# A change to a kernel

A Trainium2 kernel in raw Bass. Each change is traced through the code before it is run; then its result is given, and at the end why.

## The inputs

From the reference program:

~~~python
kernel_name = 'mk_macaron_d1_jaxref_r4_1f1334'
~~~

The reference program's inputs, by name, type and shape:

~~~text
L0_attn_x: float32 [8, 1024, 256]
L0_attn_Wa: float32 [256, 64]
L0_attn_ba: float32 [64]
L0_attn_Wb: float32 [256, 64]
L0_attn_bb: float32 [64]
L0_attn_Wc: float32 [256, 64]
L0_attn_bc: float32 [64]
L0_attn_Wd: float32 [256, 256]
L0_attn_bd: float32 [256]
L0_attn_Wy: float32 [64, 256]
L0_attn_by: float32 [256]
L0_ffn_ln_gamma: float32 [256]
L0_ffn_ln_beta: float32 [256]
L0_ffn_fc1_q: int32 [256, 1024]
L0_ffn_fc1_scales: float32 [2, 1024]
L0_ffn_fc1_bias: float32 [1024]
L0_ffn_fc2_q: int32 [1024, 256]
L0_ffn_fc2_scales: float32 [8, 256]
L0_ffn_fc2_bias: float32 [256]
~~~

## The kernel

This version passes the check below. Parts that the changes do not touch are left out, as marked.

~~~python
from contextlib import ExitStack
import concourse.bass as bass
from concourse import mybir
ALU = mybir.AluOpType
ACT = mybir.ActivationFunctionType
AX = mybir.AxisListType
F32 = mybir.dt.float32
F32R = mybir.dt.float32r
I32 = mybir.dt.int32
P = 128
TILE = 512
SUB = TILE // P
LAG = 4
WIDE = 4096.0
EPS = 1e-5
ZERO_POINT = 128.0
def macaron_kernel(nc, x, wa, ba, wb, bb, wc, bc, wd, bd, wy, by, gamma, beta,
                   q1, s1, b1, q2, s2, b2, out):
    B, S, D = x.shape
    N = wa.shape[1]
    F = q1.shape[1]
    NT = B * S // TILE
    KC = D // P
    FC = F // P
    PAIRS = (NT - 6) // 2
    NATIVE = 2
    SPLIT = FC - NATIVE
    SUMS = SPLIT + 1
    BANKS = (((1, 1, 2, 1, 0, 2, 1, 0), (0, 0, 0, 2, 1, 0, 2, 1)),
             ((2, 2, 1, 2, 0, 1, 2, 0), (0, 0, 0, 1, 2, 0, 1, 2)))
# ... lines 31 to 40 stand in the diff
    assert s1.shape[0] == KC and s2.shape[0] == FC
    x_view = x.rearrange("b s d -> (b s) d").rearrange("(t a p) d -> p t a d", p=P, a=SUB)
    out_view = out.rearrange("b s d -> (b s) d").rearrange("(t a p) d -> p t a d", p=P, a=SUB)
    R_S1, R_B1 = 0, KC * FC
    R_S2 = R_B1 + FC
    R_B2 = R_S2 + FC * KC
    R_GAMMA = R_B2 + KC
    R_BETA = R_GAMMA + KC
    R_AB = R_BETA + KC
    R_C = R_AB + 1
    ROWS = R_C + 1
    with ExitStack() as ctx:
        def sb(name, shape, dt=F32):
            return ctx.enter_context(nc.sbuf_tensor(name, shape, dt))
        def sem(name):
            return ctx.enter_context(nc.semaphore(name))
        resid = sb("resid", [P, NT, SUB, D])
        q1_int = sb("q1_int", [P, KC, F], I32)
        q2_int = sb("q2_int", [P, FC, D], I32)
        q1_sb = sb("q1_sb", [P, KC, F], F32R)
        q1_low = sb("q1_low", [P, KC, F], F32R)
# ... lines 62 to 68 stand in the diff
        wc_parts = sb("wc_parts", [P, KC, 2, N], F32R)
        wy_hi = sb("wy_hi", [P, D], F32R)
        wy_lo = sb("wy_lo", [P, D], F32R)
        bias_parts = sb("bias_parts", [P, 2, D], F32R)
        ones = sb("ones", [P, P], F32R)
        rows = sb("rows", [ROWS, P])
        cols = sb("cols", [P, ROWS])
        ident = sb("ident", [P, P])
# ... lines 77 to 81 left out
        rstd = sb("rstd", [P, 2, SUB])
        shift = sb("shift", [P, 2, SUB])
# ... lines 84 to 86 left out
        xhat = sb("xhat", [P, SUB, D])
# ... lines 88 to 97 left out
        s2_wide = z_acc[:, 0, :, :].rearrange("p k n -> p (k n)")[:, 0:NATIVE * D].rearrange(
            "p (g d) -> p g d", g=NATIVE)
        assert FC * D == 2 * KC * TILE
        xn = q2_int[:, :, :].bitcast(F32).rearrange("p g d -> p (g d)")\
            .rearrange("p (b k n) -> p b k n", b=2, k=KC)
        xn_hi, xn_lo = h_hi, h_lo
        a_sb, b_sb, c_sb = u_sb[0:N, :, :], y_sb[0:N, 0:2, :], g_full[0:N, :, :]
        drive, state = y_sb[0:N, 2:4, :], z_acc[0:N, 0, :, :]
# ... lines 106 to 115 stand in the diff
        ps_tr2 = ps_z[:, 2, :]
        back_banks = (ps_tr[:, :], ps_fc1[:, 0, 0, :])
        ps_ab = ps_z[:, 0, :]
# ... lines 119 to 129 stand in the diff
        rows_turned = sem("rows_turned")
        cols_ready = sem("cols_ready")
        q1_ready = sem("q1_ready")
        q2_ready = sem("q2_ready")
        s2_loaded = sem("s2_loaded")
        w2_int_ready = sem("w2_int_ready")
        w2_ready = sem("w2_ready")
        largest_found = sem("largest_found")
        largest_turned = sem("largest_turned")
# ... lines 139 to 141 left out
        raw_zero = sem("raw_zero")
        mixer_rounded = sem("mixer_rounded")
        mixer_ready = sem("mixer_ready")
        stored = sem("stored")
        stats_done = sem("stats_done")
        aggr_done = sem("aggr_done")
        terms_ready = sem("terms_ready")
# ... lines 149 to 154 stand in the diff
        h_hi_ready = sem("h_hi_ready")
        h_ready = sem("h_ready")
        fc1_done = sem("fc1_done")
# ... lines 158 to 164 left out
        ffn_added = sem("ffn_added")
# ... lines 166 to 168 left out
        b_ready = sem("b_ready")
        c_part_ready = sem("c_part_ready")
        c_sum_ready = sem("c_sum_ready")
# ... lines 172 to 179 left out
        mix_added = sem("mix_added")
        def col(r):
            return cols[:, r:r + 1]
        def wait(eng, signal, count):
            if type(count) is not int or count > 0:
                eng.wait_ge(signal, count)
# ... lines 186 to 193 left out
        def slot_free(step, g):
            return 2 * step - (6 if g - 4 >= NATIVE else 2 * (FC - SPLIT) + 6)
        def bank_of(g, n, par):
            return ps_z[:, BANKS[par][n][g], :]
        def filled_before(bank, g, n, ff, par):
            here = [(j, m) for j in range(FC) for m in range(KC)]
            before = here[:here.index((g, n))] if g < FC else here
            for back, uses, p in ((0, before, par), (1, here, 1 - par)):
# ... lines 202 to 208 stand in the diff
            with eng.Fori(0, PAIRS) as i:
                tile(2 * i + 2, 0, 2, 3)
                tile(2 * i + 3, 1, 2, 3)
            for behind in (3, 2, 1, 0):
                tile(NT - 1 - behind, 1 - behind % 2, 2, behind)
        def each_tile(tile):
            for t in range(NT):
                tile(t, t % 2, min(t, 2), min(NT - 1 - t, 3))
# ... lines 217 to 236 stand in the diff
            for at in (0, N):
                sp.dma_start(wy_raw[at:at + N, :], wy).then_inc(mixer_loaded, 16)
            for at in (0, 32):
                for i, v in enumerate((by, bd)):
                    bias = v.rearrange("(a b n) -> a b n", a=1, b=1).broadcast_to([1, 2, D])
# ... lines 242 to 259 stand in the diff
            nc.gpsimd.memset(ident[:, :], 0.0).then_inc(ident_zero, 1)
            pool.wait_ge(ident_zero, 1)
            nc.gpsimd.affine_select(out=ident[:, :], in_=ident[:, :], compare_op=ALU.not_equal, fill=1.0,
                                    base=0, pattern=[[-1, P]], channel_multiplier=1).then_inc(consts_ready, 1)
# ... lines 264 to 270 stand in the diff
            def rsqrt(ln, twice):
                pool.wait_ge(aggr_done, ln + 1)
                wait(pool, xhat_ready, ln)
                n = 2 if twice else 1
                if twice:
                    nc.gpsimd.tensor_scalar(var_terms[:, 0, :], mean_var[:, :, 1], 1.0 + EPS, EPS * EPS,
                                            ALU.mult, ALU.add)
                    nc.gpsimd.tensor_scalar(var_terms[:, 1, :], mean_var[:, :, 1], 4.0, 4.0 * EPS,
                                            ALU.mult, ALU.add)
                else:
                    nc.gpsimd.tensor_scalar(var_terms[:, 0, :], mean_var[:, :, 1], 1.0, EPS, ALU.mult, ALU.add)
                nc.gpsimd.tensor_scalar(neg_mean[:, :], mean_var[:, :, 0], -1.0, 0.0, ALU.mult,
                                        ALU.add).then_inc(terms_ready, 1)
                pool.wait_ge(terms_ready, ln + 1)
                nc.gpsimd.tensor_tensor(rstd[:, 0:n, :], var_terms[:, 0:n, :], minus_half[:, 0:n, :],
                                        ALU.pow).then_inc(rstd_ready, 1)
                pool.wait_ge(rstd_ready, ln + 1)
                if twice:
                    nc.gpsimd.tensor_scalar(res_scale[:, :], rstd[:, 1, :], 1.0, 1.0, ALU.mult, ALU.add)
                means = neg_mean[:, :].rearrange("p (o a) -> p o a", o=1).broadcast_to([P, n, SUB])
                nc.gpsimd.tensor_tensor(shift[:, 0:n, :], rstd[:, 0:n, :], means, ALU.mult).then_inc(shift_ready, 1)
            def normalise(ln, t, blocks=range(SUB)):
                if blocks[0] == 0:
                    pool.wait_ge(shift_ready, ln + 1)
                    wait(pool, turned, 2 * ln)
# ... lines 296 to 306 stand in the diff
                if blocks[-1] == SUB - 1:
                    last.then_inc(resid_scaled, 1)
            def h_low(ln, ff, par, c):
                pool.wait_ge(h_hi_ready, 2 * ff + (c + 1))
                wait(pool, fc1_done, FC * ff - FC)
                nc.gpsimd.tensor_tensor(h_lo[:, par, c, :], h_full[:, c, :], h_hi[:, par, c, :].bitcast(F32),
                                        ALU.subtract).then_inc(h_ready, 1)
# ... lines 314 to 321 left out
            def xn_low(t, par, c):
                pool.wait_ge(turned_out, 2 * t + (2 * NT + c + 1))
                nc.gpsimd.tensor_tensor(xn_lo[:, par, c, :], xn[:, par, c, :], xn_hi[:, par, c, :].bitcast(F32),
                                        ALU.subtract).then_inc(xn_ready, 1)
            def cs_low(t, par):
# ... lines 327 to 333 left out
                nc.gpsimd.tensor_tensor(cs_parts[N:2 * N, par, :], cs_full, cs_parts[0:N, par, :].bitcast(F32),
                                        ALU.subtract).then_inc(cs_lo_ready, 1)
                pool.wait_ge(cs_lo_ready, t + 1)
# ... lines 337 to 368 stand in the diff
                                            ALU.mult).then_inc(w2_ready, 1)
                each_tile(tile)
                g_low(ff0 + NT - 1, FC - 1, 1)
            feed_forward(0, 0)
# ... lines 373 to 380 stand in the diff
                    else:
                        h_low(2 * NT, NT, 0, c)
                if behind == 1:
                    residual(t + (NT + 2), 0)
            each_tile(mixer_tile)
            cs_low(NT - 1, 1)
# ... lines 387 to 403 stand in the diff
                    act.wait_ge(turned, 2 * ln + (c + 1))
                    wait(act, h_ready, 2 * ff + (c - 1))
                    nc.scalar.activation(h_full[:, c, :], bank[:, :], ACT.Identity, bias=col(R_BETA + c),
                                         scale=col(R_GAMMA + c)).then_inc(turned_out, 1)
                if 1 in outs:
# ... lines 409 to 414 stand in the diff
                nc.scalar.activation(u_sb[:, f % 2, :], ps_fc1[:, f % 2, 0, :], ACT.Identity,
                                     bias=col(R_B1 + f), scale=col(R_S1 + f)).then_inc(u_ready, 1)
            def first_sum(ff, par):
                for n in range(KC):
                    act.wait_ge(fc2_done, 2 * (FC * ff + (NATIVE - 1)) + (n + 1))
                    wait(act, back_done, 2 * ff - 2)
                    nc.scalar.activation(z_acc[:, par, n, :], bank_of(NATIVE - 1, n, par), ACT.Identity,
                                         bias=col(R_B2 + n)).then_inc(z_added[n], 1)
# ... lines 423 to 434 left out
            def turn_out(t, par, c, outs=(0, 1), bank=ps_tr):
                if 0 in outs:
                    act.wait_ge(turned, 2 * t + (2 * NT + c + 1))
                    nc.scalar.activation(xn[:, par, c, :], bank[:, :], ACT.Copy)
                if 1 in outs:
                    if type(t) is int and t < 2:
                        act.wait_ge(fc1_done, FC * (NT - 1 + t))
                    nc.scalar.activation(xn_hi[:, par, c, :], bank[:, :], ACT.Copy).then_inc(turned_out, 1)
            def feed_forward(ff0, ln0):
                def tile(t, par, before, behind):
                    ff, ln = t + ff0, t + ln0
                    for f in range(FC):
                        first_group(FC * ff + f, f)
                        if f >= 1:
# ... lines 449 to 455 stand in the diff
                                affine(ln + 1, ff + 1, 1 - par, c, (rounded,))
                            elif ff0 == 0:
                                turn_out(0, 0, c, (rounded,))
# ... lines 459 to 468 stand in the diff
            def mixer_tile(t, par, before, behind):
                act.wait_ge(ab_done, t + 1)
                nc.scalar.activation(a_sb[:, par, :], ps_ab[0:N, :], ACT.Sigmoid,
                                     bias=cols[0:N, R_AB:R_AB + 1]).then_inc(a_ready, 1)
                nc.scalar.activation(b_sb[:, par, :], ps_ab[N:2 * N, :], ACT.Identity,
                                     bias=cols[N:2 * N, R_AB:R_AB + 1]).then_inc(b_ready, 1)
                act.wait_ge(c_done, t + 1)
                nc.scalar.activation(c_part, ps_c[N:2 * N, :], ACT.Identity,
                                     bias=cols[N:2 * N, R_C:R_C + 1]).then_inc(c_part_ready, 1)
                for c in range(KC) if before else ():
                    if behind:
                        turn_out(t + 1, 1 - par, c, bank=(ps_tr, ps_tr2)[c])
                    else:
# ... lines 482 to 500 stand in the diff
            feed_forward(NT, 2 * NT)
        @block.vector
        def _(dve):
            def statistics(t, blocks=range(SUB)):
                for a in blocks:
                    last = nc.vector.bn_stats(stats[:, a, :], resid[:, t, a, :])
                if blocks[-1] == SUB - 1:
                    last.then_inc(stats_done, 1)
            def variance(ln):
                dve.wait_ge(stats_done, ln + 1)
                wait(dve, terms_ready, ln)
# ... lines 512 to 528 left out
            def add_ffn(ff, t, half, bank=back_banks[0]):
# ... lines 530 to 532 left out
                nc.vector.scalar_tensor_tensor(out=part, in0=bank.rearrange("p (a d) -> p a d", a=2),
                                               scalar=0.25, in1=part, op0=ALU.mult,
                                               op1=ALU.add).then_inc(ffn_added, 1)
            def feed_forward(ff0, ln0):
                def tile(t, par, before, behind):
                    ff, ln = t + ff0, t + ln0
                    for f in range(FC):
                        here = f >= LAG
                        group = (ff if here else ff - 1, (f - LAG) % FC, par if here else 1 - par)
                        if before or here:
                            add_group(*group, range(1))
# ... lines 544 to 555 stand in the diff
                            variance(ln0 + 2)
                        if (behind >= 3 or ff0 == 0) and f in STATISTICS_AT:
                            if behind >= 3 and ff0 == 0 and f == STATISTICS_AT[0]:
                                dve.wait_ge(x_loaded[1 - par], 8 * t + (32 if par == 0 else 40))
                            statistics(t + 3 if behind >= 3 else 2 - behind, halves[STATISTICS_AT.index(f)])
                            if f == STATISTICS_AT[1]:
                                variance(ln + 3)
# ... lines 563 to 573 stand in the diff
                    variance(ln0 + 1)
                over_tiles(dve, tile)
                end = ff0 + NT
                for f in range(LAG):
# ... lines 578 to 618 stand in the diff
                        nc.vector.tensor_scalar(whole.bitcast(F32), whole, -ZERO_POINT, None,
                                                ALU.add).then_inc(wide_full, 1)
                        dve.wait_ge(wide_full, i + 1)
                        nc.vector.tensor_tensor(low, whole.bitcast(F32), high.bitcast(F32),
                                                ALU.subtract).then_inc(wide_ready, 1)
            feed_forward(0, 0)
            def scan(t, par):
                dve.wait_ge(b_ready, t + 1)
                nc.vector.scalar_tensor_tensor(out=drive[:, par, :], in0=a_sb[:, par, :], scalar=1.0,
                                               in1=b_sb[:, par, :], op0=ALU.subtract,
                                               op1=ALU.mult).then_inc(drive_ready, 1)
                dve.wait_ge(drive_ready, t + 1)
                nc.vector.tensor_tensor_scan(state[:, par, :], a_sb[:, par, :], drive[:, par, :],
                                             state[:, 0, TILE - 1:TILE] if par else 0.0,
                                             ALU.mult, ALU.subtract).then_inc(state_ready, 1)
            def mixer_tile(t, par, before, behind):
                twice = behind < 2
                t2 = 1 - behind if twice else t + 2
# ... lines 637 to 645 stand in the diff
                dve.wait_ge(state_ready, t + 1)
                dve.wait_ge(c_ready, t + 1)
                wait(dve, cs_lo_ready, t)
                nc.vector.tensor_tensor(cs_full, c_sb[:, par, :], state[:, par, :], ALU.mult).then_inc(cs_ready, 1)
# ... lines 650 to 652 left out
        def _(pe):
            pe.wait_ge(consts_ready, 1)
            pe.wait_ge(rows_loaded, 16 * 6)
            pe.wait_ge(mixer_rows_loaded, 16 * 3)
            nc.tensor.transpose(ps_tr2[:, 0:ROWS], rows[:, :], ident[0:ROWS, 0:ROWS]).then_inc(rows_turned, 1)
            def turn(ln, c, bank=ps_tr, banks=1):
                pe.wait_ge(xhat_ready, ln + 1)
                wait(pe, turned_out, 2 * ln + (c - banks + 1))
                for a in range(SUB):
                    last = nc.tensor.transpose(bank[:, a * P:(a + 1) * P], xhat[:, a, c * P:(c + 1) * P],
                                               ident[:, :])
                last.then_inc(turned, 1)
# ... lines 665 to 696 left out
            def turn_back(ff, par, half, turns, bank=back_banks[0]):
# ... lines 698 to 700 left out
                wait(pe, ffn_added, 2 * ff + (half if bank is back_banks[0] else 0))
                for a in range(2):
                    at = (2 * half + a) * P
                    for n in range(KC):
                        last = nc.tensor.transpose(bank[:, a * D + n * P:a * D + (n + 1) * P],
                                                   z_acc[:, par, n, at:at + P], ident[:, :])
                last.then_inc(back_done, 1)
            def feed_forward(ff0, ln0):
                def tile(t, par, before, behind):
# ... lines 710 to 726 stand in the diff
                over_tiles(pe, tile)
                end = ff0 + NT
                for f in range(LAG):
                    fc2(end - 1, FC + f - LAG, 1)
                    if ff0 == 0 and f < 2:
                        if f == 0:
                            pe.wait_ge(mixer_ready, 1)
# ... lines 734 to 736 left out
                        if f == 0:
                            pe.wait_ge(ffn_added, 2 * NT - 2)
                        turn(NT + 1, f)
                if ff0:
# ... lines 741 to 759 stand in the diff
                        mm.then_inc(mix_done, 1)
            def wait_bank(bank):
                chunk, count = filled_before(bank, FC, 0, NT - 1, 1)
                pe.wait_ge(z_added[chunk], count)
            def mixer_tile(t, par, before, behind):
                pe.wait_ge(turned_out, 2 * t + (2 * NT + 2))
                if before:
                    pe.wait_ge(b_ready, t)
                else:
                    wait_bank(0)
                products(ps_ab, [(wab_sb[:, k, :], xn[:, par, k, :]) for k in range(KC)]).then_inc(ab_done, 1)
# ... lines 771 to 782 left out
                if before == 1:
                    pe.wait_ge(ffn_added, 2 * NT)
                turn(t + (NT + 1), 0, ps_tr, before)
                turn(t + (NT + 1), 1, ps_tr2, 2)
                if before == 2:
# ... lines 788 to 793 stand in the diff
            def program():
                feed_forward(0, 0)
# ... lines 796 to 807 stand in the diff
                q1_parts, q2_parts = (q1_sb,), (q2_sb,)
                program()
            with pe.Else():
                q1_parts, q2_parts = (q1_sb, q1_low), (q2_sb, q2_low)
# ... lines 812 to 833 left out
~~~

## The check

Each version is built for the chip and then run in the instruction-level simulator with its race detector on. The run must end, and the outputs must be finite and agree with the reference within bounds. A version can fail by a data race, a semaphore race, a deadlock, NaN or inf, wrong values, a read of memory that it has not written, or a refusal by the build. The simulator fills memory that was never written with NaN and refuses most reads of bytes that still belong to an earlier tile.

## Change 1, to the kernel above

~~~diff
--- before.py
+++ after.py
@@ -31,10 +31,13 @@
     STATISTICS_AT = (4, 5)
     RESIDUAL_AT = 1
     RSQRT_AT = 2
-    NORMALISE_AT = (5, 6)
-    TURN_AT = (0, 2)
-    TURN_OUT_AT = (((0, 0), 1), ((0, 1), 2), ((1, 0), 2), ((1, 1), 3))
-    LOWER_PART_AT = (3, 4)
+    NORMALISE_AT = ((6, 7), (5, 6), (5, 6))
+    TURN_AT = ((4, 5), (1, 3), (0, 2))
+    TURN_OUT_AT = ((((0, 0), 5), ((0, 1), 5), ((1, 0), 6), ((1, 1), 6)),
+                   (((0, 0), 2), ((0, 1), 3), ((1, 0), 4), ((1, 1), 4)),
+                   (((0, 0), 1), ((0, 1), 2), ((1, 0), 2), ((1, 1), 3)))
+    LOWER_PART_AT = ((6, 7), (4, 5), (3, 4))
+    WARM_UP = (20, 10)
     TURN_BACK_AT = (5, 6)
     ADD_AT = (5, 6)
     assert KC == 2 and 2 * N == P and S == 2 * TILE and FC == 8 and NT % 2 == 0
@@ -62,7 +65,7 @@
         q2_sb = sb("q2_sb", [P, SPLIT, D], F32R)
         q2_low = sb("q2_low", [P, SPLIT, D], F32R)
         w2_full = sb("w2_full", [P, NATIVE, D])
-        largest = sb("largest", [P, 4])
+        largest = sb("largest", [P, 6])
         wide_flag = sb("wide_flag", [1, 1], I32)
         wab_sb = sb("wab_sb", [P, KC, 2 * N])
         wd_sb = sb("wd_sb", [P, KC, D])
@@ -106,10 +109,9 @@
         scratch = q1_int[:, :, :].bitcast(F32).rearrange("p k f -> p (k f)").rearrange("p (b n) -> p b n", n=TILE)
         c_part, c_sum, cs_full = (scratch[0:N, i, :] for i in range(3))
         cs_parts = sb("cs_parts", [P, 2, TILE], F32R)
-        raw = resid[:, NT - 1, :, :].rearrange("p a d -> p (a d)")
-        bias_raw = raw[:, 0:2 * D].rearrange("p (b d) -> p b d", b=2)
-        wy_raw = raw[:, 2 * D:3 * D]
-        wc_raw = raw[:, 3 * D:3 * D + KC * N].rearrange("p (k n) -> p k n", k=KC)
+        bias_raw = sb("bias_raw", [P, 2, D])
+        wy_raw = sb("wy_raw", [P, D])
+        wc_raw = sb("wc_raw", [P, KC, N])
         ps_fc1 = ctx.enter_context(nc.psum_tensor("ps_fc1", [P, 2, KC, TILE], F32))
         ps_z = ctx.enter_context(nc.psum_tensor("ps_z", [P, 3, TILE], F32))
         ps_tr = ctx.enter_context(nc.psum_tensor("ps_tr", [P, TILE], F32))
@@ -119,11 +121,12 @@
         ps_c = ps_z[:, 1, :]
         ps_mix = ps_fc1
         x_loaded = [sem("x_loaded_even"), sem("x_loaded_odd")]
+        x_half_loaded = sem("x_half_loaded")
         rows_zero = sem("rows_zero")
         rows_loaded = sem("rows_loaded")
         mixer_rows_loaded = sem("mixer_rows_loaded")
-        q1_loaded = sem("q1_loaded")
-        q2_loaded = sem("q2_loaded")
+        q1_loaded = [sem(f"q1_loaded{k}") for k in range(KC)]
+        q2_loaded = [sem(f"q2_loaded{k}") for k in range(KC)]
         mixer_loaded = sem("mixer_loaded")
         ident_zero = sem("ident_zero")
         consts_ready = sem("consts_ready")
@@ -149,6 +152,7 @@
         rstd_ready = sem("rstd_ready")
         shift_ready = sem("shift_ready")
         xhat_ready = sem("xhat_ready")
+        xhat_half_ready = sem("xhat_half_ready")
         resid_scaled = sem("resid_scaled")
         turned = sem("turned")
         turned_out = sem("turned_out")
@@ -202,7 +206,12 @@
                 for j, m in reversed(uses):
                     if BANKS[p][m][j] == bank:
                         return m, SUMS * (ff - back) + added_after(j)
+        def mix_bank(t, par, half):
+            if type(t) is int and t == NT - 1:
+                return ps_z[:, half, :]
+            return ps_mix[:, par, half, :]
         halves = (range(0, SUB // 2), range(SUB // 2, SUB))
+        q2_halves = (slice(0, FC // 2), slice(FC // 2, FC))
         def over_tiles(eng, tile):
             tile(0, 0, 0, 3)
             tile(1, 1, 1, 3)
@@ -217,20 +226,20 @@
         block = ctx.enter_context(nc.Block())
         @block.sync
         def _(sp):
-            sp.dma_start(resid[:, 0, :, :], x_view[:, 0, :, :]).then_inc(x_loaded[0], 16)
-            sp.wait_ge(rows_zero, 1)
-            small = [(s1.rearrange("k (c p) -> (k c) p", p=P), R_S1, KC * FC),
-                     (b1.rearrange("(c p) -> c p", p=P), R_B1, FC),
-                     (s2.rearrange("g (n p) -> (g n) p", p=P), R_S2, FC * KC),
-                     (b2.rearrange("(n p) -> n p", p=P), R_B2, KC),
-                     (gamma.rearrange("(k p) -> k p", p=P), R_GAMMA, KC),
-                     (beta.rearrange("(k p) -> k p", p=P), R_BETA, KC)]
-            for src, r, n in small:
-                sp.dma_start(rows[r:r + n, :], src).then_inc(rows_loaded, 16)
+            sp.dma_start(resid[:, 0, 0:2, :], x_view[:, 0, 0:2, :]).then_inc(x_half_loaded, 16)
+            sp.dma_start(resid[:, 0, 2:4, :], x_view[:, 0, 2:4, :]).then_inc(x_loaded[0], 16)
+            for k in range(KC):
+                sp.dma_start(q1_int[:, k, :], q1[k * P:(k + 1) * P, :]).then_inc(q1_loaded[k], 16)
+            q2_view = q2.rearrange("(g p) d -> p g d", p=P)
+            for k, part in enumerate(q2_halves):
+                sp.dma_start(q2_int[:, part, :], q2_view[:, part, :]).then_inc(q2_loaded[k], 16)
             sp.dma_start(s2_wide, s2[0:NATIVE, :].rearrange("(o g) d -> o g d", o=1).broadcast_to(
                 [P, NATIVE, D])).then_inc(s2_loaded, 16)
             sp.dma_start(resid[:, 1, :, :], x_view[:, 1, :, :]).then_inc(x_loaded[1], 16)
-            for dst, src in ((wab_sb[:, :, 0:N], wa), (wab_sb[:, :, N:2 * N], wb), (wc_raw, wc),
+            for par in range(2):
+                sp.wait_ge(x_loaded[par], 16)
+                sp.dma_start(resid[:, 2 + par, :, :], x_view[:, 2 + par, :, :]).then_inc(x_loaded[par], 16)
+            for dst, src in ((wab_sb[:, :, 0:N], wa), (wab_sb[:, :, N:2 * N], wb), (wc_raw[:, :, :], wc),
                              (wd_sb[:, :, :], wd)):
                 sp.dma_start(dst, src.rearrange("(k p) n -> p k n", p=P)).then_inc(mixer_loaded, 16)
             sp.wait_ge(raw_zero, 1)
@@ -242,18 +251,17 @@
                     sp.dma_start(bias_raw[at + i:at + i + 1, :, :], bias).then_inc(mixer_loaded, 16)
             with sp.Fori(0, NT // 2 - 2) as i:
                 for par in range(2):
-                    sp.wait_ge(x_loaded[par], 16 * i + 16)
-                    sp.dma_start(resid[:, 2 * i + (2 + par), :, :],
-                                 x_view[:, 2 * i + (2 + par), :, :]).then_inc(x_loaded[par], 16)
-            sp.wait_ge(mixer_ready, 1)
-            for par in range(2):
-                sp.wait_ge(x_loaded[par], 8 * NT - 16)
-                sp.dma_start(resid[:, NT - 2 + par, :, :],
-                             x_view[:, NT - 2 + par, :, :]).then_inc(x_loaded[par], 16)
-            with sp.Fori(0, NT) as t:
+                    sp.wait_ge(x_loaded[par], 16 * i + 32)
+                    sp.dma_start(resid[:, 2 * i + (4 + par), :, :],
+                                 x_view[:, 2 * i + (4 + par), :, :]).then_inc(x_loaded[par], 16)
+            with sp.Fori(0, NT - 1) as t:
                 sp.wait_ge(ffn_added, 2 * t + (2 * NT + 2))
                 sp.dma_start(out_view[:, t, :, :], resid[:, t, :, :]).then_inc(stored, 16)
-            sp.wait_ge(stored, 16 * NT)
+            for half in range(2):
+                blocks = slice(2 * half, 2 * half + 2)
+                sp.wait_ge(ffn_added, 4 * NT - 1 + half)
+                sp.dma_start(out_view[:, NT - 1, blocks, :], resid[:, NT - 1, blocks, :]).then_inc(stored, 16)
+            sp.wait_ge(stored, 16 * NT + 16)
         @block.gpsimd
         def _(pool):
             nc.gpsimd.memset(rows[:, :], 0.0).then_inc(rows_zero, 1)
@@ -264,7 +272,7 @@
             pool.wait_ge(consts_ready, 1)
             nc.gpsimd.memset(minus_half[:, :, :], -0.5).then_inc(consts_ready, 1)
             pool.wait_ge(consts_ready, 2)
-            nc.gpsimd.memset(bias_raw, 0.0).then_inc(raw_zero, 1)
+            nc.gpsimd.memset(bias_raw[:, :, :], 0.0).then_inc(raw_zero, 1)
             for v, r, at in ((ba, R_AB, 0), (bb, R_AB, N), (bc, R_C, N)):
                 pool.dma_start(rows[r:r + 1, at:at + N],
                                v.rearrange("(a n) -> a n", a=1)).then_inc(mixer_rows_loaded, 16)
@@ -296,11 +304,13 @@
                 for a in blocks:
                     last = nc.gpsimd.tensor_scalar(xhat[:, a, :], resid[:, t, a, :], rstd[:, 0, a:a + 1],
                                                    shift[:, 0, a:a + 1], ALU.mult, ALU.add)
-                if blocks[-1] == SUB - 1:
+                if blocks[-1] == SUB - 1 or ln == 0:
                     last.then_inc(xhat_ready, 1)
             def residual(ln, t, blocks=range(SUB)):
                 if blocks[0] == 0:
                     pool.wait_ge(xhat_ready, ln + 1)
+                    if ln == 0:
+                        pool.wait_ge(xhat_half_ready, 1)
                 for a in blocks:
                     last = nc.gpsimd.tensor_scalar(resid[:, t, a, :], resid[:, t, a, :], res_scale[:, a:a + 1],
                                                    shift[:, 1, a:a + 1], ALU.mult, ALU.add)
@@ -337,32 +347,34 @@
             def feed_forward(ff0, ln0):
                 def tile(t, par, before, behind):
                     ff, ln = t + ff0, t + ln0
+                    lower_at, normalise_at = LOWER_PART_AT[before], NORMALISE_AT[before]
                     for f in range(FC):
                         if f >= 1:
                             g_low(ff, f - 1, par)
                         elif before:
                             g_low(ff - 1, FC - 1, 1 - par)
-                        if f in LOWER_PART_AT:
+                        else:
+                            rsqrt(ln0 + 1, True)
+                            normalise(ln0 + 1, 1)
+                        if f in lower_at:
                             if behind >= 1:
-                                h_low(ln + 1, ff + 1, 1 - par, LOWER_PART_AT.index(f))
+                                h_low(ln + 1, ff + 1, 1 - par, lower_at.index(f))
                             elif ff0 == 0:
-                                xn_low(0, 0, LOWER_PART_AT.index(f))
+                                xn_low(0, 0, lower_at.index(f))
                         if behind >= 2 or ff0 == 0:
                             t2, twice = (t + 2, True) if behind >= 2 else (1 - behind, False)
                             if f == RSQRT_AT:
                                 rsqrt(ln + 2, twice)
-                            if f in NORMALISE_AT:
-                                normalise(ln + 2, t2, halves[NORMALISE_AT.index(f)])
+                            if f in normalise_at:
+                                normalise(ln + 2, t2, halves[normalise_at.index(f)])
                         if behind >= 1 and f == RESIDUAL_AT:
                             residual(ln + 1, t + 1)
                 if ff0 == 0:
                     rsqrt(ln0, True)
-                    normalise(ln0, 0)
+                    normalise(ln0, 0, halves[0])
                     residual(ln0, 0)
                     for c in range(KC):
                         h_low(ln0, ff0, 0, c)
-                    rsqrt(ln0 + 1, True)
-                    normalise(ln0 + 1, 1)
                     pool.wait_ge(s2_loaded, 16)
                     pool.wait_ge(w2_int_ready, 1)
                     nc.gpsimd.tensor_tensor(w2_full[:, :, :], w2_full[:, :, :], s2_wide,
@@ -373,8 +385,8 @@
             def mixer_tile(t, par, before, behind):
                 if before:
                     cs_low(t - 1, 1 - par)
-                twice = behind < 2
-                rsqrt(t + (NT + 2), twice)
+                if behind:
+                    rsqrt(t + (NT + 2), behind == 1)
                 for c in range(KC):
                     if behind:
                         xn_low(t + 1, 1 - par, c)
@@ -387,17 +399,23 @@
             feed_forward(NT, 2 * NT)
         @block.scalar
         def _(act):
-            act.dma_start(q1_int[:, :, :], q1.rearrange("(k p) f -> p k f", p=P)).then_inc(q1_loaded, 16)
-            act.dma_start(q2_int[:, :, :], q2.rearrange("(g p) d -> p g d", p=P)).then_inc(q2_loaded, 16)
+            act.wait_ge(rows_zero, 1)
+            small = [(s1.rearrange("k (c p) -> (k c) p", p=P), R_S1, KC * FC),
+                     (b1.rearrange("(c p) -> c p", p=P), R_B1, FC),
+                     (s2.rearrange("g (n p) -> (g n) p", p=P), R_S2, FC * KC),
+                     (b2.rearrange("(n p) -> n p", p=P), R_B2, KC),
+                     (gamma.rearrange("(k p) -> k p", p=P), R_GAMMA, KC),
+                     (beta.rearrange("(k p) -> k p", p=P), R_BETA, KC)]
+            for src, r, n in small:
+                act.dma_start(rows[r:r + n, :], src).then_inc(rows_loaded, 16)
             act.wait_ge(consts_ready, 2)
             nc.scalar.activation(silu_table[:, :], minus_half[:, 0, 0:1], ACT.Silu)
-            act.wait_ge(q1_loaded, 16)
-            nc.scalar.activation(q1_sb[:, :, :], q1_int[:, :, :], ACT.Copy, bias=-ZERO_POINT).then_inc(q1_ready, 1)
             act.wait_ge(rows_turned, 1)
             nc.scalar.activation(cols[:, :], ps_tr2[:, 0:ROWS], ACT.Copy).then_inc(cols_ready, 1)
-            act.wait_ge(q2_loaded, 16)
-            nc.scalar.activation(q2_sb[:, :, :], q2_int[:, NATIVE:FC, :], ACT.Copy,
-                                 bias=-ZERO_POINT).then_inc(q2_ready, 1)
+            for k in range(KC):
+                act.wait_ge(q1_loaded[k], 16)
+                nc.scalar.activation(q1_sb[:, k, :], q1_int[:, k, :], ACT.Copy,
+                                     bias=-ZERO_POINT).then_inc(q1_ready, 1)
             act.wait_ge(cols_ready, 1)
             def affine(ln, ff, par, c, outs=(0, 1), bank=ps_tr):
                 if 0 in outs:
@@ -409,6 +427,13 @@
                     act.wait_ge(turned_out, 2 * ln + (c + 1))
                     wait(act, fc1_done, FC * ff - FC)
                     nc.scalar.activation(h_hi[:, par, c, :], h_full[:, c, :], ACT.Copy).then_inc(h_hi_ready, 1)
+            def normalise(ln, t, blocks, signal):
+                act.wait_ge(shift_ready, ln + 1)
+                wait(act, turned, 2 * ln)
+                for a in blocks:
+                    last = nc.scalar.activation(xhat[:, a, :], resid[:, t, a, :], ACT.Identity,
+                                                bias=shift[:, 0, a:a + 1], scale=rstd[:, 0, a:a + 1])
+                last.then_inc(signal, 1)
             def first_group(step, f):
                 act.wait_ge(fc1_done, step + 1)
                 wait(act, y_ready, step - 1)
@@ -449,7 +474,7 @@
                             silu(ff, f - 1, par)
                         elif before:
                             silu(ff - 1, FC - 1, 1 - par)
-                        for (c, rounded), at in TURN_OUT_AT:
+                        for (c, rounded), at in TURN_OUT_AT[before]:
                             if at != f:
                                 continue
                             if behind:
@@ -459,10 +484,15 @@
                         if f - LAG == NATIVE - 1:
                             first_sum(ff, par)
                 if ff0 == 0:
+                    normalise(ln0, 0, halves[1], xhat_half_ready)
                     for c in range(KC):
                         affine(ln0, ff0, 0, c, bank=(ps_tr, ps_tr2)[c])
+                    for k in range(KC):
+                        act.wait_ge(q2_loaded[k], 16)
                     nc.scalar.activation(w2_full[:, :, :], q2_int[:, 0:NATIVE, :], ACT.Copy,
                                          bias=-ZERO_POINT).then_inc(w2_int_ready, 1)
+                    nc.scalar.activation(q2_sb[:, :, :], q2_int[:, NATIVE:FC, :], ACT.Copy,
+                                         bias=-ZERO_POINT).then_inc(q2_ready, 1)
                 over_tiles(act, tile)
                 silu(ff0 + NT - 1, FC - 1, 1)
             feed_forward(0, 0)
@@ -482,19 +512,13 @@
                         affine(2 * NT, NT, 0, c, bank=(ps_tr, ps_tr2)[c])
                 act.wait_ge(c_sum_ready, t + 1)
                 nc.scalar.activation(c_sb[:, par, :], c_sum, ACT.Tanh).then_inc(c_ready, 1)
-                normalise(t + (NT + 2), 1 - behind if behind < 2 else t + 2)
-                if not behind:
+                if behind:
+                    normalise(t + (NT + 2), 0 if behind == 1 else t + 2, range(SUB), xhat_ready)
+                else:
                     nc.scalar.activation(silu_table[:, :], minus_half[:, 0, 0:1], ACT.Silu)
                 act.wait_ge(cs_ready, t + 1)
                 wait(act, mix_done, 2 * t - 2)
                 nc.scalar.activation(cs_parts[0:N, par, :], cs_full, ACT.Copy).then_inc(cs_hi_ready, 1)
-            def normalise(ln, t):
-                act.wait_ge(shift_ready, ln + 1)
-                act.wait_ge(turned, 2 * ln)
-                for a in range(SUB):
-                    last = nc.scalar.activation(xhat[:, a, :], resid[:, t, a, :], ACT.Identity,
-                                                bias=shift[:, 0, a:a + 1], scale=rstd[:, 0, a:a + 1])
-                last.then_inc(xhat_ready, 1)
             for c in range(KC):
                 turn_out(1, 1, c)
             over_tiles(act, mixer_tile)
@@ -544,12 +568,12 @@
                         second_group(FC * ff + f, f)
                         if before or here:
                             add_group(*group, range(1, KC))
-                        if ff0 and not before and f == 0:
+                        if ff0 and not before and f == 1:
                             for half in range(2):
                                 add_mixer(NT - 1, 1, half)
-                        if ff0 == 0 and not before and f == 3:
-                            prepare_mixer()
-                        if not before and f == 1:
+                        if ff0 == 0 and f == STATISTICS_AT[0]:
+                            prepare_mixer(behind)
+                        if not before and f == 3:
                             if ff0 == 0:
                                 dve.wait_ge(x_loaded[0], 32)
                             statistics(2)
@@ -563,11 +587,16 @@
                         if before and f in ADD_AT:
                             add_ffn(ff - 1, t - 1, ADD_AT.index(f))
                 if ff0 == 0:
+                    nc.vector.tensor_scalar(ones[:, :], ident[:, :], 0.0, 1.0, ALU.mult, ALU.add)
+                    dve.wait_ge(x_half_loaded, 16)
+                    statistics(0, halves[0])
                     dve.wait_ge(x_loaded[0], 16)
-                    statistics(0)
+                    statistics(0, halves[1])
                     variance(ln0)
-                    largest_of(0, q1_sb, q1_ready, 1)
-                    largest_of(1, q2_sb, q2_ready, 1)
+                    for k in range(KC):
+                        largest_of(k, q1_int[:, k, :], q1_loaded[k])
+                    for k, part in enumerate(q2_halves):
+                        largest_of(KC + k, q2_int[:, part, :].rearrange("p g d -> p (g d)"), q2_loaded[k])
                     find_width()
                     dve.wait_ge(x_loaded[1], 16)
                     statistics(1)
@@ -578,41 +607,49 @@
                     add_group(end - 1, FC + f - LAG, 1)
                 for half in range(2):
                     add_ffn(end - 1, NT - 1, half, back_banks[half if ff0 else 0])
-            def prepare_mixer():
-                nc.vector.tensor_scalar(ones[:, :], ident[:, :], 0.0, 1.0, ALU.mult, ALU.add)
-                dve.wait_ge(mixer_loaded, 16 * 10)
-                nc.vector.tensor_copy(wc_parts[:, :, 0, :], wc_raw)
-                nc.vector.tensor_copy(wy_hi[:, :], wy_raw)
-                nc.vector.tensor_copy(bias_parts[:, :, :], bias_raw).then_inc(mixer_rounded, 1)
+            def prepare_mixer(behind):
+                if behind == 3:
+                    return
+                if behind == 2:
+                    dve.wait_ge(mixer_loaded, 16 * 10)
+                    nc.vector.tensor_copy(wc_parts[:, :, 0, :], wc_raw[:, :, :])
+                    nc.vector.tensor_copy(wy_hi[:, :], wy_raw[:, :])
+                    nc.vector.tensor_copy(bias_parts[:, :, :], bias_raw[:, :, :]).then_inc(mixer_rounded, 1)
+                    return
                 dve.wait_ge(mixer_rounded, 1)
-                nc.vector.tensor_tensor(wc_parts[:, :, 1, :], wc_raw, wc_parts[:, :, 0, :].bitcast(F32),
-                                        ALU.subtract)
-                nc.vector.tensor_tensor(wy_lo[:, :], wy_raw, wy_hi[:, :].bitcast(F32), ALU.subtract)
+                if behind == 1:
+                    nc.vector.tensor_tensor(wc_parts[:, :, 1, :], wc_raw[:, :, :],
+                                            wc_parts[:, :, 0, :].bitcast(F32), ALU.subtract)
+                    nc.vector.tensor_tensor(wy_lo[:, :], wy_raw[:, :], wy_hi[:, :].bitcast(F32), ALU.subtract)
+                    return
                 nc.vector.tensor_tensor(bias_parts[32:34, :, :], bias_raw[32:34, :, :],
                                         bias_parts[32:34, :, :].bitcast(F32),
                                         ALU.subtract).then_inc(mixer_ready, 1)
             def add_mixer(t, par, half):
                 dve.wait_ge(mix_done, 2 * t + (half + 1))
                 part = resid[:, t, 2 * half:2 * half + 2, :]
-                nc.vector.tensor_tensor(part, ps_mix[:, par, half, :].rearrange("p (a d) -> p a d", a=2), part,
+                nc.vector.tensor_tensor(part, mix_bank(t, par, half).rearrange("p (a d) -> p a d", a=2), part,
                                         ALU.add).then_inc(mix_added, 1)
-            def largest_of(i, q, ready, count):
-                dve.wait_ge(ready, count)
-                nc.vector.tensor_reduce(out=largest[:, i:i + 1], in_=q[:, :, :].bitcast(F32), axis=AX.XY,
-                                        op=ALU.max, apply_absolute_value=True).then_inc(largest_found, 1)
+            def largest_of(i, q, loaded):
+                dve.wait_ge(loaded, 16)
+                nc.vector.tensor_reduce(out=largest[:, i:i + 1], in_=q, axis=AX.X, op=ALU.max,
+                                        apply_absolute_value=True).then_inc(largest_found, 1)
             def find_width():
-                dve.wait_ge(largest_found, 2)
-                nc.vector.tensor_reduce(out=largest[:, 2:3], in_=largest[:, 0:2], axis=AX.X,
+                dve.wait_ge(largest_found, 4)
+                nc.vector.tensor_reduce(out=largest[:, 4:5], in_=largest[:, 0:4], axis=AX.X,
                                         op=ALU.max).then_inc(largest_found, 1)
                 dve.wait_ge(largest_turned, 1)
-                nc.vector.tensor_reduce(out=largest[0:1, 3:4], in_=ps_z[0:1, 0, 0:P], axis=AX.X,
+                nc.vector.tensor_reduce(out=largest[0:1, 5:6], in_=ps_z[0:1, 0, 0:P], axis=AX.X,
                                         op=ALU.max).then_inc(largest_found, 1)
-                dve.wait_ge(largest_found, 4)
-                nc.vector.tensor_scalar(wide_flag[:, :], largest[0:1, 3:4], WIDE, None,
+                dve.wait_ge(largest_found, 6)
+                nc.vector.tensor_scalar(wide_flag[:, :], largest[0:1, 5:6], WIDE - ZERO_POINT, None,
                                         ALU.is_ge).then_inc(flag_ready, 1)
                 dve.wait_ge(flag_ready, 1)
                 wide = dve.value_load(wide_flag[0:1, 0:1], min_val=0, max_val=1)
                 with dve.If(wide > 0):
+                    dve.wait_ge(q1_ready, KC)
+                    dve.wait_ge(q2_ready, 1)
+                    dve.wait_ge(w2_int_ready, 1)
                     chunks = [(q1_low[:, k, :], q1_sb[:, k, :], q1_int[:, k, :]) for k in range(KC)]
                     chunks += [(q2_low[:, :, :], q2_sb[:, :, :], q2_int[:, NATIVE:FC, :])]
                     for i, (low, high, whole) in enumerate(chunks):
@@ -637,9 +674,12 @@
                 if before:
                     statistics(t2)
                     variance(t + (NT + 2))
-                scan(t, par)
+                if before:
+                    scan(t, par)
                 dve.wait_ge(c_part_ready, t + 1)
                 nc.vector.tensor_tensor(c_sum, ps_c[0:N, :], c_part, ALU.add).then_inc(c_sum_ready, 1)
+                if not before:
+                    scan(t, par)
                 if before:
                     for half in range(2):
                         add_mixer(t - 1, 1 - par, half)
@@ -710,17 +750,18 @@
                     ff, ln = t + ff0, t + ln0
                     for f in range(FC):
                         fc1(FC * ff + f, ff, f, par)
+                        if ff0 and not before and f == LAG:
+                            pe.wait_ge(mix_added, 2 * NT)
                         if f >= LAG:
                             fc2(ff, f - LAG, par)
                         elif before:
                             fc2(ff - 1, FC + f - LAG, 1 - par)
-                        if (behind or ff0 == 0) and f in TURN_AT:
-                            if f == TURN_AT[0]:
+                        if (behind or ff0 == 0) and f in TURN_AT[before]:
+                            if f == TURN_AT[before][0]:
                                 wait(pe, ffn_added, 2 * ff - 2)
-                            turn(ln + 1, TURN_AT.index(f))
-                        if ff0 and not before and f == 0:
+                            turn(ln + 1, TURN_AT[before].index(f))
+                        if ff0 and not before and f == 1:
                             y_products(NT - 1, 1)
-                            pe.wait_ge(mix_added, 2 * NT)
                         if before and f in TURN_BACK_AT:
                             turn_back(ff - 1, 1 - par, TURN_BACK_AT.index(f),
                                       2 * ln + (4 if behind or ff0 == 0 else 2))
@@ -741,19 +782,19 @@
                     for half in range(2):
                         turn_back(end - 1, 1, half, 6 * NT, back_banks[half])
             def d_products(t, par, half):
-                nc.tensor.matmul(ps_mix[:, par, half, :], ones[:, :],
+                nc.tensor.matmul(mix_bank(t, par, half), ones[:, :],
                                  bias_parts[:, :, :].rearrange("p b d -> p (b d)"), start=True, stop=False,
                                  skip_group_check=True)
                 for a in range(2):
                     at = (2 * half + a) * P
                     for k in range(KC):
-                        nc.tensor.matmul(ps_mix[:, par, half, a * D:(a + 1) * D], xn[:, par, k, at:at + P],
+                        nc.tensor.matmul(mix_bank(t, par, half)[:, a * D:(a + 1) * D], xn[:, par, k, at:at + P],
                                          wd_sb[:, k, :], start=False, stop=False, skip_group_check=True)
             def y_products(t, par):
                 pe.wait_ge(cs_lo_ready, t + 1)
                 for a in range(SUB):
                     for w in (wy_hi, wy_lo):
-                        mm = nc.tensor.matmul(ps_mix[:, par, a // 2, (a % 2) * D:(a % 2 + 1) * D],
+                        mm = nc.tensor.matmul(mix_bank(t, par, a // 2)[:, (a % 2) * D:(a % 2 + 1) * D],
                                               cs_parts[:, par, a * P:(a + 1) * P], w[:, :], start=False,
                                               stop=a % 2 == 1 and w is wy_lo, skip_group_check=True)
                     if a % 2:
@@ -788,6 +829,8 @@
                     y_products(t - 1, 1 - par)
                 wait(pe, mix_added, 2 * t - 2)
                 for half in range(2):
+                    if before == 2 and not behind:
+                        pe.wait_ge((b_ready, c_sum_ready)[half], NT)
                     d_products(t, par, half)
                 if before == 1:
                     y_products(t - 1, 1 - par)
@@ -796,12 +839,17 @@
                 over_tiles(pe, mixer_tile)
                 pe.wait_ge(mix_added, 2 * NT - 2)
                 feed_forward(NT, 2 * NT)
+            def warm_up(count):
+                for _ in range(count):
+                    nc.tensor.matmul(ps_fc1[:, 0, 0, 0:P], ident[:, :], ident[:, :], start=True, stop=True)
+            warm_up(WARM_UP[0])
             pe.wait_ge(cols_ready, 1)
+            pe.wait_ge(xhat_half_ready, 1)
             for c in range(KC):
                 turn(0, c, (ps_tr, ps_tr2)[c], 2)
-            pe.wait_ge(largest_found, 3)
-            nc.tensor.transpose(ps_z[0:1, 0, 0:P], largest[:, 2:3], ident[:, :]).then_inc(largest_turned, 1)
-            pe.wait_ge(cols_ready, 1)
+            warm_up(WARM_UP[1])
+            pe.wait_ge(largest_found, 5)
+            nc.tensor.transpose(ps_z[0:1, 0, 0:P], largest[:, 4:5], ident[:, :]).then_inc(largest_turned, 1)
             pe.wait_ge(flag_ready, 1)
             wide = pe.value_load(wide_flag[0:1, 0:1], min_val=0, max_val=1)
             with pe.If(wide < 1):
~~~

### Trace

1. Hunks in order.
- Schedule tables become indexed by `before`; `WARM_UP` is added.
- `largest` grows to 6 columns. `bias_raw`, `wy_raw`, `wc_raw` leave `resid[:, NT - 1]` for buffers of their own.
- New semaphores: `x_half_loaded`, `xhat_half_ready`, lists `q1_loaded`, `q2_loaded`.
- `mix_bank` puts tile NT-1's mix into `ps_z[:, 0]` and `ps_z[:, 1]`.
- SP queue: x tile 0 in halves, q1/q2 in parts, tiles 2 and 3 early, split last store.
- Pool: `normalise` signals at ln 0 after its first half; `residual` waits on ACT's half; `rsqrt(ln0 + 1, True)` moves into tile 0.
- ACT: loads the small rows, converts q1 in two parts, normalises the other half, converts q2 later.
- DVE: `ones` moves to the start; `largest_of` reads the integers; `prepare_mixer` is spread over tiles; `scan` moves at the first mixer tile.
- PE: warm-up matmuls, moved turns, `y_products(NT - 1, 1)` at f 1, `mix_added` wait at LAG.

2. x loads. `x_loaded[0]` gets 16 from the second half of tile 0, 32 from tile 2. SP waits 16 before tile 2, and `16 * i + 32` before tile `2 * i + 4 + par`: i = 0 loads 4 and 5, i = NT/2-3 loads NT-2 and NT-1. DVE at t = 0 waits `x_loaded[1]` at 32 for tile 3, which is right. The first half has its own semaphore, so no count mixes. This closes.

3. Stores. The loop gives NT-1 increments, the halves two, and `16 * NT + 16` equals 16(NT+1). The last halves wait 4NT-1 and 4NT on `ffn_added`, the two increments of the last tile. This closes.

4. Rows and raw buffers. ACT waits `rows_zero` before its six row loads, and PE waits `16 * 6`. `bias_raw` is zeroed by Pool before `raw_zero`, and SP waits on that before the bias loads. The loads on `mixer_loaded` are 4 + 2 + 4 = 10, matching `16 * 10`. `prepare_mixer` at behind 2 rounds, behind 1 and 0 subtract after `mixer_rounded`, each once because those tiles are emitted once. `mixer_ready` comes on the last. These counts close.

5. `largest` counting. Two q1 parts and two q2 parts give `largest_found` 4; the combined column gives 5, PE's wait; the row reduction gives 6, awaited by the flag. Comparing raw magnitudes with `WIDE - ZERO_POINT` = 3968 covers every |q-128| of 4096 or more. In the wide branch DVE waits for `q1_ready` 2, `q2_ready` and `w2_int_ready` before it rewrites `q1_int`. Could that wait cycle? ACT reaches the last two after `turned`, which PE issues before it needs `largest_found`. No cycle is visible.

6. The first normalise. Pool writes xhat blocks 0, 1 and raises `xhat_ready`; ACT writes blocks 2, 3 after `shift_ready` 1 and raises `xhat_half_ready`. PE waits for both before `turn(0, ...)`. `residual(0)` overwrites `resid[:, 0]` after `xhat_half_ready`, so ACT's reads are done; the later `rsqrt(1)` follows on Pool and its rewrite of `rstd`, `shift` is likewise after that wait. The test `ln == 0` meets only plain ints, since Pool's tiles come from the `range(NT)` of `each_tile`.

7. The moved `ones`. DVE's `feed_forward` at `ff0 == 0` now begins:
`nc.vector.tensor_scalar(ones[:, :], ident[:, :], 0.0, 1.0, ALU.mult, ALU.add)`
followed by `dve.wait_ge(x_half_loaded, 16)`. Who writes `ident`? Pool: `nc.gpsimd.memset(ident[:, :], 0.0).then_inc(ident_zero, 1)`, then `affine_select(...)` with `consts_ready`, after the `rows` memset. What orders DVE behind that? Before the call `feed_forward(0, 0)` the printed body of `def _(dve)` holds only function definitions. Inside `feed_forward`, `tile` is only defined before this line, so `variance`, `second_group` and `add_group` have not run. The new line itself has no wait on `consts_ready`.

8. Did the old place need a wait? `prepare_mixer` ran in tile 0 at f 3, after DVE had waited on fc1 work. PE starts with `pe.wait_ge(consts_ready, 1)`, so that chain implied a finished `ident`. The move takes the read ahead of the whole chain. The Trainium skill's overview says that engines have their own instruction streams and synchronise only through semaphores; no semaphore stands between this read and Pool's two writes. Lines 512 to 528 are left out; they sit between the bodies of `variance` and `add_ffn`, and no printed line shows a wait there at the block's level.

9. Effect of the read. It may occur before `ident` is written at all. Multiplying by 0.0 does not clean a NaN, so `ones` could become NaN and reach `d_products`. Independently of the values, the DVE read and Pool's writes of the same SBUF bytes are unordered.

10. Warm-up. PE's matmuls read `ident` after its own `consts_ready` wait and write `ps_fc1[:, 0, 0, 0:P]`; the first real fc1 is on the same engine and starts its own group. No other engine reads that bank before fc1 signals. This closes.

11. The mix bank of tile NT-1. Half 0 writes `ps_z[:, 0]` after `b_ready` NT, when ACT has read both a and b from it. Half 1 writes `ps_z[:, 1]` after `c_sum_ready` NT; DVE's sum itself follows `c_part_ready`, so ACT's read is done too. In the second feed-forward, fc2 starts at f = LAG, where PE waits `mix_added` 2NT. DVE issues `add_mixer(NT - 1, 1, half)` at f 1, before f 4, and PE issues the `y_products` at f 1, so no deadlock arises.

12. The second `rsqrt(ln0 + 1, True)`. The mixer's last tile now skips it and its normalise under `if behind`, and tile 0 of each feed-forward performs it at f 0 on Pool. At ln0 = 2NT, every ln still has one `rsqrt`, in order. In the first mixer tile, `scan` after `c_sum` depends only on `b_ready`; ACT's `c_sum_ready` wait is met without scan. This closes.

13. Weighing. The remaining counts close. The fault met first is the unordered read of `ident` by the very first DVE instruction, against Pool's memset and affine_select. It stands on every schedule, since no wait orders it. NaN in `ones` or a report of unwritten memory are possible other faces of the same fault, but a race detector sees the missing edge directly. The forecast is a data race on `ident`.

Verdict before the run: it fails with a data race (chance of passing: 7 in 100).

### Result

The version read memory that it had not written, or went out of bounds.

~~~text
RuntimeError: Attempt to read data for sbuf tensor ident (id: 25) accessed memory that's uninitialized
~~~

## Trying a fix

Step 7 found this fault: the uninitialised `ident` (id 25) of the message is the operand of DVE's moved `ones` line, which no wait holds behind Pool's writes. `affine_select` raises `consts_ready` to 1, so DVE has to wait for 1 there.

~~~diff
--- before.py
+++ after.py
@@ -588,4 +588,5 @@
                             add_ffn(ff - 1, t - 1, ADD_AT.index(f))
                 if ff0 == 0:
+                    dve.wait_ge(consts_ready, 1)
                     nc.vector.tensor_scalar(ones[:, :], ident[:, :], 0.0, 1.0, ALU.mult, ALU.add)
                     dve.wait_ge(x_half_loaded, 16)
~~~

Count 1 on `consts_ready` comes from `affine_select`, itself after the memset, so `ident` is complete when DVE reads it. Pool raises the semaphore to 2 only after its own wait for 1, so that increment cannot race with the new wait. Pool needs nothing from DVE before then, so no cycle forms. The remaining risk is a second fault further on, since the run stopped early: PE's reliance on indirect order for `q1_sb` and `q2_sb`, or the rewritten schedule tables. Chance of passing: 80 in 100.

The patched version failed with a data race.

~~~text
RaceCondition: Single-core race (core 0)
WRITE(stats) without proper synchronization with prior op READ(stats) which is DVE instruction #36, but this WRITE is only synchronized with DVE instructions through #34.
Prior Instruction I-3842 : DVE BNStatsAggregate out=[dt.float32@mean_var_set:[[8, 128], [1, 2]]] in=[dt.float32@stats_set:[[24, 128], [1, 6]]] 
Current Instruction I-3850 : DVE BNStats wait:S[x_loaded_odd]>=32 out=[dt.float32@stats_set:[[24, 128], [1, 6]]] in=[dt.float32@resid_set+3072:[[16384, 128], [1, 256]]] 
~~~

### A second try, on top of the first

The run shows the `ident` fault gone and another, which it hid, now in view. The WRITE(stats) is I-3850, a `bn_stats` behind `x_loaded_odd` >= 32: `statistics(3)` in tile 0 at f 4, since offset 3072 is three tiles of 1024 elements. The READ(stats) is DVE #36, the aggregate in `variance(ln0 + 2)`; the write is covered only through #34. The change moved that variance from f 1 to f 3, so the step at f 4 follows too soon; the steps between likely covered it before. The second feed-forward has the same pair. A repair has to order the refill of `stats` behind this aggregate. Pool's `aggr_done` wait of `ln + 1` gives the count after `variance(ln)`, so `ln0 + 3` here. Waiting at f 4 keeps the moved schedule and serves both passes.

~~~diff
--- before.py
+++ after.py
@@ -579,4 +579,6 @@
                             statistics(2)
                             variance(ln0 + 2)
+                        if not before and f == STATISTICS_AT[0]:
+                            dve.wait_ge(aggr_done, ln0 + 3)
                         if (behind >= 3 or ff0 == 0) and f in STATISTICS_AT:
                             if behind >= 3 and ff0 == 0 and f == STATISTICS_AT[0]:
~~~

DVE itself raises `aggr_done` to `ln0 + 3` at f 3, ahead of the wait in its own stream, so the wait cannot block for good, and the aggregate's read is finished before `stats` is refilled. Later increments come from DVE after the wait, so none races with it. Only tile 0 of each feed-forward is touched. The risk is a count in left-out `variance` that differs from the printed Pool wait, or a third fault later in the run. Chance of passing: 77 in 100.

The patched version passed the check.

The pass bears out both added waits together; the patched version was not run on a chip. The first run with `consts_ready` alone had already moved past the first message. Each wait supplies an order that the code lacked, so the patch cures both faults. That the steps between covered the old place, and that DVE raises `aggr_done`, rest on left-out lines.

## Why change 1 failed

The first rule is the check's own: memory must be written before it is read. In the passing kernel `largest_of(0, q1_sb, q1_ready, 1)` stood ahead of `prepare_mixer`, and ACT raised `q1_ready` only after `act.wait_ge(consts_ready, 2)`.

On a chip the missing order between the engines is real. Whether `ones` goes wrong there is unclear: finite leftover bytes times 0.0 plus 1.0 still give 1.0, while a NaN or infinity would not.

The second rule is the race detector's: program order on DVE does not by itself order a compute instruction's write behind an earlier compute instruction's read of the same buffer. A wait on a counted signal, or an explicit drain, must show that the read is finished. Before the change two more steps of f, with their waits, lay between the aggregate and the refill; that they supplied the order is only likely, since parts of them are left out. Whether the refill would overtake the aggregate on a chip was not shown.

The trace in hindsight. Steps 7 to 9 reached the first cause, but step 13 named the wrong symptom. It put unwritten memory second, without asking what the checker meets first. DVE's read is unguarded and leads its queue, while Pool clears `rows` before it touches `ident`, so the read likely came before any write.

Step 8 credits waits on fc1 work without quoting them; printed protections were `q1_ready`, behind ACT's `consts_ready` wait, and `largest_turned` in `find_width`, behind PE's.

Step 1 omitted a move: `if not before and f == 1:` became `f == 3`. No step asked whether `stats` could be refilled while still being aggregated, so "The remaining counts close" in step 13 passed over the second fault.

To carry over. When an instruction moves on an engine's queue, list the waits it used to stand behind and check that its inputs are written. If the read can run before the first write, the unwritten-memory check may stop the run ahead of any race report. Then check what now follows closer behind it: a buffer that it reads may be refilled too soon, on the same engine too.
